# A change to a kernel

A Trainium2 kernel in Tile. Each change is traced through the code before it is run; then its result is given, and at the end why.

## The inputs

The reference program's inputs, by name, type and shape:

~~~text
L0_attn_x: float32 [2, 2048, 256]
L0_attn_lambdas: float32 [6, 1, 1, 256]
L0_attn_k_A: float32 [256, 64]
L0_attn_k_B: float32 [64, 256]
L0_attn_g_A: float32 [256, 128]
L0_attn_g_B: float32 [128, 256]
L0_attn_w_A: float32 [256, 64]
L0_attn_w_B: float32 [64, 256]
L0_attn_w_miu: float32 [1, 1, 256]
L0_attn_a_A: float32 [256, 64]
L0_attn_a_B: float32 [64, 256]
L0_attn_a_time: float32 [1, 1, 256]
L0_attn_x_A: float32 [256, 192]
L0_attn_x_B: float32 [6, 32, 256]
L0_attn_x_miu: float32 [1, 1, 256]
L0_attn_x_time: float32 [4, 64]
L0_attn_gn_gamma: float32 [256]
L0_attn_gn_beta: float32 [256]
L0_attn_rW: float32 [256, 256]
L0_attn_kW: float32 [256, 256]
L0_attn_vW: float32 [256, 256]
L0_attn_oW: float32 [256, 256]
L0_ffn_wi: float32 [1024, 256]
L0_ffn_bi: float32 [1024]
L0_ffn_wo: float32 [256, 1024]
L0_ffn_bo: float32 [256]
L0_ffn_lora_A: float32 [8, 16, 256]
L0_ffn_lora_B: float32 [8, 1024, 16]
L0_ffn_gate_w: float32 [8, 256]
L0_ffn_gate_b: float32 [8]
~~~

## The kernel

This version passes the check below.

~~~python
import heapq
import math
from contextlib import ExitStack
import concourse.bass as bass
import concourse.tile as tile
from concourse import mybir
from concourse.masks import make_identity
from concourse._compat import with_exitstack
F32 = mybir.dt.float32
U8 = mybir.dt.uint8
AF = mybir.ActivationFunctionType
ALU = mybir.AluOpType
AX = mybir.AxisListType
P = 128
B, T, C = 2, 2048, 256
H, HS = 4, 64
DFF, E, R = 1024, 8, 16
L = 64
SUP = 256
NK = SUP // (B * L)
NCH = SUP // L
LEVELS = [1, 2, 4, 8, 16, 32]
LMAX = LEVELS[-1]
LN_EPS = 1e-5
GN_EPS = 1e-5 * H
DW = 66
LOG_TINY = -87.3365
CV = {"lam": 0, "x_miu": 6, "w_miu": 7, "a_time": 8, "x_time": 9}
@with_exitstack
def timemix_gated_by_lora_experts(ctx: ExitStack, tc: tile.TileContext, a: dict, out: bass.AP):
    nc = tc.nc
    PS = bass.MemoryType.PSUM
    const = ctx.enter_context(tc.tile_pool(name="const", bufs=1))
    wp = ctx.enter_context(tc.tile_pool(name="weights", bufs=1))
    hold = ctx.enter_context(tc.tile_pool(name="hold", bufs=1))
    sb2 = ctx.enter_context(tc.tile_pool(name="sb2", bufs=2))
    sb1 = ctx.enter_context(tc.tile_pool(name="sb1", bufs=1))
    ps_f = ctx.enter_context(tc.tile_pool(name="ps_f", bufs=4, space=PS))
    ps_inv = ctx.enter_context(tc.tile_pool(name="ps_inv", bufs=1, space=PS))
    ps_ch = ctx.enter_context(tc.tile_pool(name="ps_ch", bufs=1, space=PS))
    def psf(name):
        return ps_f.tile([P, 512], F32, tag="f", name=name)
    def t512(tag, name, bufs=None):
        return sb2.tile([P, 2, SUP], F32, tag=tag, name=name, bufs=bufs)
    ET = mybir.EngineType
    ctx.enter_context(tc.manual_schedule(engines={ET.PE, ET.DVE, ET.Activation, ET.Pool}))
    matmul = nc.tensor.matmul
    def transpose(out, in_):
        nc.tensor.transpose(out, in_, ident)
    xin = a["x"].rearrange("(b n k p) c -> b n p k c", b=B, k=NK, p=L)
    xout = out.rearrange("b (n k p) c -> b n p k c", k=NK, p=L)
    NBLK = B * T // SUP
    xs_t = {}
    def half(b):
        return slice(L * b, L * b + L)
    def load_x(i):
        if i < NBLK and i not in xs_t:
            t = sb2.tile([P, NK, C], F32, tag="x", name=f"x{i}", bufs=6)
            for b in range(B):
                nc.sync.dma_start(out=t[half(b)], in_=xin[b, i])
            xs_t[i] = t
    load_x(0)
    TURNS = 12
    AT = {
        "stats": 6.6, "root_x": 10.45, "inv_x": 10.49, "xn": 10.7, "xTp": 11.65, "dx": 11.7, "xm": 11.8, "lgp": 0.4,
        "mixp": 0.42, "top": 1.5, "gt": 2.2, "rank": 2.7, "ex": 3.2, "vsum": 3.7, "mix12": 2.3, "mix04": 3.4,
        "mix35": 4.3, "rp": 4.4, "wkp": 5.4, "vp": 6.4, "kp": 7.4, "ssp": 8.4, "dec": 8.7, "ggp": 9.4,
        "root_k": 10.45, "kn": 10.6, "av": 10.9, "rk": 11.9, "bop": 12.5, "eye": -0.2, "query2": 1.7, "key2": 1.72,
        "query4": 3.7, "key4": 3.72, "query8": 5.7, "key8": 5.72, "query16": 7.7, "key16": 7.72, "query32": 9.7,
        "key32": 9.72, "BT0": -0.3, "BT1": 1.4, "ysum": 5.9, "gmean": 6.5, "ysq": 7.8, "gvar": 8.6, "root_y": 10.45,
        "inv_y": 10.5, "scale": 10.8, "gp": 11.8, "ygp": 12.85, "op": 13.6, "la": -0.9, "first": 0.4, "last": 0.95,
    }
    PROFILE = [1, 1, 0.7, 1, 0.7, 1.2, 1.2, 0.8, 1.2, 1.8, 1, 1]
    cvec = const.tile([P, 2, 10], F32, name="cvec")
    nc.sync.dma_start(out=cvec, in_=a["cvec"].rearrange("(m p) j -> p m j", p=P))
    gateb = const.tile([P, E], F32, name="gateb")
    nc.sync.dma_start(out=gateb, in_=a["gate_b"].partition_broadcast(P))
    def weight(name, rows=P):
        src = a[name]
        k, n = src.shape[0] // rows, src.shape[1]
        t = wp.tile([rows, k, n], F32, name=f"w_{name}")
        nc.sync.dma_start(out=t, in_=src.rearrange("(k p) n -> p k n", p=rows))
        return t
    lgT = weight("lgT")
    xA = weight("x_A")
    xB = weight("x_B", 96)
    rWT = weight("rWT")
    lBT = weight("lBT")
    wiT = weight("wiT")
    load_x(1)
    vWT = weight("vWT")
    gA = weight("g_A")
    wkA = weight("wkA")
    aA = weight("a_A")
    aB = wp.tile([P, C], F32, name="w_a_B")
    for b in range(2):
        nc.sync.dma_start(out=aB[half(b)], in_=a["a_B"])
    kWT = weight("kWT")
    wkB = weight("wkB")
    woT = weight("woT")
    gB = weight("g_B")
    oWT = weight("oWT")
    biT = const.tile([P, DFF // P], F32, name="biT")
    nc.sync.dma_start(out=biT, in_=a["bi"].rearrange("(k p) -> p k", p=P), allow_slow_non_contiguous=True)
    gamma = const.tile([P, C], F32, name="gamma")
    nc.sync.dma_start(out=gamma, in_=a["gn_gamma"].partition_broadcast(P))
    beta = const.tile([P, C], F32, name="beta")
    nc.sync.dma_start(out=beta, in_=a["gn_beta"].partition_broadcast(P))
    bo2 = const.tile([P, C], F32, name="bo2")
    nc.sync.dma_start(out=bo2, in_=a["bo"].partition_broadcast(P))
    ident = const.tile([P, P], F32, name="ident")
    make_identity(nc, ident)
    eye = const.tile([P, L], F32, name="eye")
    for b in range(B):
        nc.vector.tensor_copy(eye[half(b)], ident[half(b), half(b)])
    ones = const.tile([P, P], F32, name="ones")
    nc.gpsimd.memset(ones, 1.0)
    lower = const.tile([P, E, E], F32, name="lower")
    nc.gpsimd.memset(lower, 1.0)
    nc.gpsimd.affine_select(out=lower, in_=lower, compare_op=ALU.is_gt, fill=0.0, base=0,
                            pattern=[[1, E], [-1, E]], channel_multiplier=0)
    mask = const.tile([P, len(LEVELS), LMAX], U8, name="mask")
    maskT = const.tile([P, len(LEVELS), LMAX], U8, name="maskT")
    def constants():
        at = -TURNS + 2.96
        yield at
        for t in STbuf:
            nc.gpsimd.memset(t, 0.0)
        for t in Dbuf + M1buf:
            nc.vector.memset(t, 0.0)
            at += 1
            yield at
        nc.vector.tensor_scalar(bo2, bo2, 2.0, None, ALU.mult)
        nc.gpsimd.memset(xtsel, 0.0)
        for c in range(2):
            for par in range(2):
                rows = slice(64 * par, 64 * par + 64)
                nc.vector.tensor_copy(xtsel[rows, c, 2 * c + par : 2 * c + par + 1],
                                      cvec[rows, c, CV["x_time"] : CV["x_time"] + 1])
        for m, second in ((mask, 0), (maskT, 1)):
            mf = hold.tile([P, len(LEVELS) * LMAX], F32, name=f"mf{second}")
            nc.gpsimd.memset(mf, 1.0)
            for li, h in enumerate(LEVELS):
                n, lo = LMAX // h, second * h
                for b in range(B):
                    mv = mf[half(b), li * LMAX : (li + 1) * LMAX].rearrange("p (n h) -> p n h", h=h)
                    nc.gpsimd.affine_select(out=mv, in_=mv, compare_op=ALU.is_ge, fill=0.0, base=-lo,
                                            pattern=[[-2 * h, n], [0, h]], channel_multiplier=1)
                    nc.gpsimd.affine_select(out=mv, in_=mv, compare_op=ALU.is_ge, fill=0.0, base=lo + h - 1,
                                            pattern=[[2 * h, n], [0, h]], channel_multiplier=-1)
                if li % 3 == 2:
                    at += 0.5
                    yield at
            nc.vector.tensor_copy(m, mf.rearrange("p (l c) -> p l c", c=LMAX))
    def mask_of(m, li, h, k):
        n = LMAX // h
        v = m[:, li, :].rearrange("p (n h) -> p n h", h=h)
        return v.unsqueeze(1).broadcast_to([P, k, n, h])
    def runs(ap, h, which):
        d = len(ap.shape)
        if d == 2:
            return ap.rearrange("p (n w h) -> p n w h", w=2, h=h)[:, :, which, :]
        return ap.rearrange("p m (n w h) -> p m n w h", w=2, h=h)[:, :, :, which, :]
    xtsel = const.tile([P, 2, H], F32, name="xtsel")
    def cv(name, c, j=0):
        k = CV[name] + j
        return cvec[:, c, k : k + 1]
    Dbuf = [hold.tile([P, 2, 8 * NK, DW], F32, name=f"D{j}") for j in range(2)]
    M1buf = [hold.tile([P, NK * H, L], F32, name=f"M1_{j}") for j in range(2)]
    STbuf = [hold.tile([P, 2, B, L], F32, name=f"ST_{j}") for j in range(2)]
    first = hold.tile([P, 2, NCH, L], F32, name="first")
    nc.gpsimd.memset(first, 0.0)
    xT_last = [first]
    data = {}
    state = [0]
    count = {"M1": 0}
    def take(bufs, kind):
        count[kind] += 1
        return bufs[count[kind] % len(bufs)]
    TILES = 0.2
    def norm(i):
        base = TURNS * (i - 2)
        yield base
        load_x(i + 1)
        yield base + AT["stats"]
        q = data[i] = {}
        xt = q["x"] = xs_t.pop(i)
        st = sb1.tile([P, NK, 6], F32, tag="bst", name=f"bst{i}")
        mv = sb1.tile([P, NK, 2], F32, tag="bmv", name=f"bmv{i}")
        for k in range(NK):
            nc.vector.bn_stats(st[:, k, :], xt[:, k, :])
        for k in range(NK):
            nc.vector.bn_aggr(mv[:, k, :], st[:, k, :])
        off = sb1.tile([P, NK], F32, tag="off", name=f"off{i}")
        nc.vector.tensor_scalar(off, mv[:, :, 0], -1.0, None, ALU.mult)
        rstd = sb1.tile([P, NK], F32, tag="rstd", name=f"rstd{i}")
        nc.vector.tensor_scalar(rstd, mv[:, :, 1], LN_EPS, None, ALU.add)
        yield base + AT["root_x"]
        nc.scalar.activation(rstd, rstd, AF.Sqrt)
        yield base + AT["inv_x"]
        nc.vector.reciprocal(rstd, rstd)
        nc.gpsimd.tensor_mul(off, off, rstd)
        yield base + AT["xn"]
        xn = sb1.tile([P, NK, C], F32, tag="xn", name=f"xn{i}")
        for k in range(NK):
            nc.scalar.activation(xn[:, k, :], xt[:, k, :], AF.Identity, scale=rstd[:, k : k + 1],
                                 bias=off[:, k : k + 1])
        yield base + AT["xTp"]
        xTp = psf(f"xTp{i}").rearrange("p (c t) -> p c t", c=2)
        for c in range(2):
            for k in range(NK):
                transpose(xTp[:, c, k * P : (k + 1) * P], xn[:, k, c * P : (c + 1) * P])
        xT = q["xT"] = sb2.tile([P, 2, SUP], F32, tag="xT", name=f"xT{i}", bufs=3)
        nc.scalar.copy(xT, xTp)
        yield base + AT["dx"]
        dx = q["dx"] = sb1.tile([P, 2, SUP], F32, tag="dx", name=f"dx{i}")
        xj = xT.rearrange("p c (j t) -> p c j t", t=L)
        dj = dx.rearrange("p c (j t) -> p c j t", t=L)
        xm_, dm = xT.rearrange("p c (j t) -> p (c j) t", t=L), dx.rearrange("p c (j t) -> p (c j) t", t=L)
        nc.gpsimd.tensor_sub(dm[:, :, 1:], xm_[:, :, 0 : L - 1], xm_[:, :, 1:])
        nc.gpsimd.tensor_sub(dj[:, :, B:, 0:1], xj[:, :, 0 : NCH - B, L - 1 : L], xj[:, :, B:, 0:1])
        before = xT_last[0]
        nc.gpsimd.tensor_sub(dj[:, :, 0:B, 0:1], before[:, :, NCH - B :, L - 1 : L], xj[:, :, 0:B, 0:1])
        xT_last[0] = xj
        yield base + AT["xm"]
        xm = q["xm"] = sb1.tile([P, 2, SUP], F32, tag="xm", name=f"xm{i}")
        for c in range(2):
            nc.vector.scalar_tensor_tensor(xm[:, c, :], dx[:, c, :], cv("x_miu", c), xTp[:, c, :],
                                           ALU.mult, ALU.add)
    def front(i):
        base = TURNS * (i - 1)
        yield base + AT["lgp"]
        q = data[i]
        xT, xm, dx = q["xT"], q["xm"], q["dx"]
        lgp = psf(f"lgp{i}")[:, : NK * (P + E)].rearrange("p (k r) -> p k r", k=NK)
        for k in range(NK):
            for c in range(2):
                matmul(lgp[:, k, :], xT[:, c, k * P : (k + 1) * P], lgT[:, c, :], start=(c == 0), stop=(c == 1))
        low = q["low"] = sb2.tile([P, NK, P], F32, tag="low", name=f"low{i}", bufs=3)
        nc.scalar.copy(low, lgp[:, :, 0:P])
        lg = sb1.tile([P, NK, E], F32, tag="lg", name=f"lg{i}")
        nc.vector.tensor_tensor(lg, lgp[:, :, P:], gateb.unsqueeze(1).broadcast_to([P, NK, E]), ALU.add)
        yield base + AT["mixp"]
        mixp = psf(f"mixp{i}").rearrange("p (m t) -> p m t", m=2)
        for m in range(2):
            for c in range(2):
                matmul(mixp[:96, m, :], xA[:, c, m * 96 : (m + 1) * 96], xm[:, c, :],
                       start=(c == 0), stop=(c == 1))
        mix = sb1.tile([96, 2, SUP], F32, tag="mix", name=f"mix{i}")
        nc.scalar.activation(mix, mixp[:96], AF.Tanh)
        q["mix"] = mix
        yield base + AT["top"]
        mx = sb1.tile([P, NK], F32, tag="mx", name=f"mx{i}")
        nc.vector.tensor_reduce(mx, lg, AX.X, ALU.max)
        for k in range(NK):
            nc.vector.tensor_scalar(lg[:, k, :], lg[:, k, :], mx[:, k : k + 1], LOG_TINY,
                                    ALU.subtract, ALU.max)
        ex = sb1.tile([P, NK, E], F32, tag="ex", name=f"ex{i}")
        ey = sb1.tile([P, NK, E], F32, tag="ey", name=f"ey{i}")
        nc.scalar.activation(ex, lg, AF.Sigmoid)
        nc.scalar.activation(ey, lg, AF.Sigmoid, scale=-1.0)
        gt = sb1.tile([P, NK, E, E], F32, tag="gt", name=f"gt{i}")
        eq = sb1.tile([P, NK, E, E], F32, tag="eq", name=f"eq{i}")
        nc.gpsimd.tensor_sub(eq, lg.unsqueeze(2).broadcast_to([P, NK, E, E]), lg.unsqueeze(3).broadcast_to([P, NK, E, E]))
        yield base + AT["gt"]
        nc.vector.tensor_scalar(gt, eq, 0.0, None, ALU.is_gt)
        nc.vector.tensor_scalar(eq, eq, 0.0, None, ALU.is_equal)
        nc.gpsimd.tensor_mul(eq, eq, lower.unsqueeze(1).broadcast_to([P, NK, E, E]))
        nc.gpsimd.tensor_add(gt, gt, eq)
        yield base + AT["rank"]
        rank = sb1.tile([P, NK, E], F32, tag="rank", name=f"rank{i}")
        nc.vector.tensor_reduce(rank, gt, AX.X, ALU.add)
        oh = q["oh"] = sb2.tile([P, NK, 2, E], F32, tag="oh", name=f"oh{i}")
        for s in range(2):
            nc.vector.tensor_scalar(oh[:, :, s, :], rank, float(s), None, ALU.is_equal)
        yield base + AT["ex"]
        nc.vector.reciprocal(ey, ey)
        nc.gpsimd.tensor_mul(ex, ex, ey)
        chosen = sb1.tile([P, NK, E], F32, tag="chosen", name=f"chosen{i}")
        nc.vector.tensor_scalar(chosen, rank, 2.0, None, ALU.is_lt)
        nc.gpsimd.tensor_mul(chosen, chosen, ex)
        yield base + AT["vsum"]
        den = sb1.tile([P, NK], F32, tag="den", name=f"den{i}")
        nc.vector.tensor_reduce(den, ex, AX.X, ALU.add)
        nc.vector.reciprocal(den, den)
        vsum = q["vsum"] = sb2.tile([P, NK], F32, tag="vsum", name=f"vsum{i}", bufs=5)
        nc.vector.tensor_reduce(vsum, chosen, AX.X, ALU.add)
        nc.gpsimd.tensor_mul(vsum, vsum, den)
    def mixes(i):
        base = TURNS * (i - 1)
        yield base + AT["mix12"]
        q = data[i]
        xT, dx = q["xT"], q["dx"]
        mix = q["mix"]
        def mixed(*groups):
            mp = [psf(f"miu{i}_{g}").rearrange("p (c t) -> p c t", c=2) for g in groups]
            for c in range(2):
                for g, p in zip(groups, mp):
                    r0, m = 32 * (g % 3), g // 3
                    matmul(p[:, c, :], xB[r0 : r0 + 32, m, c * P : (c + 1) * P], mix[r0 : r0 + 32, m, :],
                           start=True, stop=True)
            xds = []
            for g, p in zip(groups, mp):
                xd = t512("ta", f"xd{i}_{g}", 6)
                for c in range(2):
                    nc.vector.scalar_tensor_tensor(xd[:, c, :], p[:, c, :], cv("lam", c, g), dx[:, c, :],
                                                   ALU.add, ALU.mult)
                nc.gpsimd.tensor_add(xd, xd, xT)
                xds.append(xd)
            return xds
        def project(w, src, name):
            p = psf(name).rearrange("p (c t) -> p c t", c=2)
            for co in range(2):
                for c in range(2):
                    matmul(p[:, co, :], w[:, c, co * P : (co + 1) * P], src[:, c, :],
                           start=(c == 0), stop=(c == 1))
            return p
        AR = q["AR"] = sb2.tile([P, 2, 516], F32, tag="AR", name=f"AR{i}")
        BK = q["BK"] = sb2.tile([P, 2, 2 * SUP], F32, tag="BK", name=f"BK{i}")
        rv = AR[:, 1, 1:513].rearrange("p (c t) -> p c t", c=2)
        av = AR[:, 0, 0:512].rearrange("p (c t) -> p c t", c=2)
        bv = BK[:, 0, :].rearrange("p (c t) -> p c t", c=2)
        kv = BK[:, 1, :].rearrange("p (c t) -> p c t", c=2)
        xw, xk = mixed(1, 2)
        yield base + AT["mix04"]
        xr, xa = mixed(0, 4)
        yield base + AT["mix35"]
        xv, xg = mixed(3, 5)
        yield base + AT["rp"]
        nc.scalar.copy(rv, project(rWT, xr, f"rp{i}"))
        yield base + AT["wkp"]
        wkp = psf(f"wkp{i}")[:, :SUP]
        for c in range(2):
            for j, src in ((0, xw), (1, xk)):
                matmul(wkp[half(j), :], wkA[:, c, half(j)], src[:, c, :], start=(c == 0), stop=(c == 1))
        wk = sb1.tile([P, SUP], F32, tag="wk", name=f"wk{i}")
        nc.scalar.activation(wk, wkp, AF.Tanh)
        aap = psf(f"aap{i}")[:, :P]
        for c in range(2):
            for j in range(2):
                matmul(aap[half(j), :], aA[:, c, :], xa[:, c, j * P : (j + 1) * P], start=(c == 0), stop=(c == 1))
        aa = sb1.tile([P, P], F32, tag="aa", name=f"aa{i}")
        nc.scalar.copy(aa, aap)
        yield base + AT["vp"]
        vp = psf(f"vp{i}").rearrange("p (k c) -> p k c", k=NK)
        for k in range(NK):
            for c in range(2):
                matmul(vp[:, k, :], xv[:, c, k * P : (k + 1) * P], vWT[:, c, :],
                       start=(c == 0), stop=(c == 1))
        V = q["V"] = sb2.tile([P, NK, C], F32, tag="V", name=f"V{i}")
        nc.scalar.copy(V, vp)
        yield base + AT["kp"]
        kp = ps_ch.tile([P, 2, 512], F32, tag="ch", name=f"kp{i}")
        for co in range(2):
            for c in range(2):
                matmul(kp[:, co, 0:SUP], kWT[:, c, co * P : (co + 1) * P], xk[:, c, :], start=(c == 0), stop=False)
        zp = psf(f"zp{i}").rearrange("p (c t) -> p c t", c=2)
        for co in range(2):
            for dst, j in ((zp[:, co, :], 0), (kp[:, co, 0:SUP], 1)):
                matmul(dst, wkB[half(j), 0, co * P : (co + 1) * P], wk[half(j), :], start=(j == 0), stop=True)
        agp = [psf(f"agp{i}")[:, 0 : 2 * P].rearrange("p (c t) -> p c t", c=2), kp[:, :, SUP : SUP + P]]
        for co in range(2):
            for j in range(2):
                matmul(agp[j][:, co, :], aB[half(j), co * P : (co + 1) * P], aa[half(j), :], start=True, stop=True)
        kp = kp[:, :, 0:SUP]
        ksq = sb1.tile([P, 2, SUP], F32, tag="ksq", name=f"ksq{i}")
        nc.scalar.activation(ksq, kp, AF.Square)
        dec = q["dec"] = sb2.tile([P, 2 * SUP], F32, tag="dec", name=f"dec{i}")
        dec3 = dec.rearrange("p (c t) -> p c t", c=2)
        for co in range(2):
            nc.scalar.activation(dec3[:, co, :], zp[:, co, :], AF.Sigmoid, bias=cv("w_miu", co))
        ag = sb1.tile([P, 2, SUP], F32, tag="ag", name=f"ag{i}")
        for j in range(2):
            for co in range(2):
                nc.scalar.activation(ag[:, co, j * P : (j + 1) * P], agp[j][:, co, :], AF.Sigmoid,
                                     bias=cv("a_time", co))
        kraw = sb1.tile([P, 2, SUP], F32, tag="kraw", name=f"kraw{i}")
        nc.scalar.copy(kraw, kp)
        yield base + AT["ssp"]
        ssp = psf(f"ssp{i}")[:, :SUP]
        for c in range(2):
            matmul(ssp, ones, ksq[:, c, :], start=(c == 0), stop=(c == 1))
        rn = sb1.tile([P, SUP], F32, tag="rn", name=f"rn{i}")
        nc.vector.tensor_scalar(rn, ssp, 1e-24, None, ALU.max)
        nc.vector.reciprocal(rn, rn)
        yield base + AT["dec"]
        nc.vector.tensor_scalar(dec, dec, 2.0**-114, math.exp(-0.5), ALU.max, ALU.mult)
        yield base + AT["ggp"]
        ggp = psf(f"ggp{i}")[:, :SUP]
        for c in range(2):
            matmul(ggp, gA[:, c, :], xg[:, c, :], start=(c == 0), stop=(c == 1))
        gg = q["gg"] = sb2.tile([P, SUP], F32, tag="gg", name=f"gg{i}", bufs=3)
        nc.scalar.activation(gg, ggp, AF.Tanh)
        yield base + AT["root_k"]
        nc.scalar.activation(rn, rn, AF.Sqrt)
        sq = t512("ta", f"sq{i}", 6)
        nc.scalar.activation(sq, dec3, AF.Sqrt)
        yield base + AT["kn"]
        kn = t512("ta", f"kn{i}", 6)
        nc.gpsimd.tensor_mul(kn, kraw, rn.unsqueeze(1).broadcast_to([P, 2, SUP]))
        nc.gpsimd.tensor_mul(kv, kn, sq)
        yield base + AT["av"]
        nc.scalar.mul(av, kn, -1.0)
        nc.vector.scalar_tensor_tensor(bv, ag, 2.0, kn, ALU.mult, ALU.mult)
        yield base + AT["rk"]
        rk = t512("ta", f"rk{i}", 6)
        nc.gpsimd.tensor_mul(rk, kn, rv)
        yield base + AT["bop"]
        bop = psf(f"bop{i}")[:, : NK * H].rearrange("p (k h) -> p k h", h=H)
        for k in range(NK):
            for c in range(2):
                matmul(bop[:, k, :], rk[:, c, k * P : (k + 1) * P], xtsel[:, c, :],
                       start=(c == 0), stop=(c == 1))
        bon = q["bon"] = sb2.tile([P, NK * H], F32, tag="bon", name=f"bon{i}", bufs=3)
        nc.vector.tensor_copy(bon, bop.rearrange("p k h -> p (k h)"))
    def levels(i):
        base = TURNS * i
        yield base + AT["eye"]
        q = data[i]
        AR, BK = q["AR"], q["BK"]
        D = q["D"] = Dbuf[i % 2]
        X = sb1.tile([P, NK * H, L], F32, tag="X", name=f"X{i}")
        Z = q["Z"] = sb2.tile([P, NK * H, L], F32, tag="Z", name=f"Z{i}")
        def blocks():
            for k in range(NK):
                for pair in range(2):
                    for b in range(B):
                        for par in range(2):
                            yield k, pair, b, par, half(par), ((pair * NK + k) * B + b) * L
        def products(li, h):
            levp = [psf(f"lev{i}_{h}_{par}").rearrange("p (m q n h) -> p m q n h", m=4 * NK, q=2, h=h)
                    for par in range(2)]
            for key in range(2):
                for k, pair, b, par, rows, c0 in blocks():
                    matmul(levp[par][half(b), (k * 2 + pair) * 2 + key], BK[rows, key, c0 : c0 + L],
                           runs(AR[rows, :, c0 : c0 + L], h, 1), start=True, stop=True)
            return levp
        def take_products(li, h, levp):
            for par in range(2):
                nc.vector.copy_predicated(
                    runs(D[:, par, :, 0:L], h, 1), mask_of(mask, li, h, 8 * NK),
                    levp[par].rearrange("p m q n h -> p (m q) n h"))
        def last_queries():
            lp = [psf(f"last{i}_{par}")[:, 0 : 4 * NK].unsqueeze(2) for par in range(2)]
            for key in range(2):
                for k, pair, b, par, rows, c0 in blocks():
                    matmul(lp[par][half(b), (k * 2 + pair) * 2 + key, :], BK[rows, key, c0 : c0 + L],
                           AR[rows, 1, c0 + L : c0 + L + 1], start=True, stop=True)
            for par in range(2):
                nc.vector.tensor_copy(
                    D[:, par].rearrange("p (m q) v -> p m q v", q=2)[:, :, 1, L : L + 1], lp[par])
        def decay_on(h):
            np_ = SUP // h
            bpv = q["bp"].rearrange("p (n w) -> p n w", w=2)
            first = bpv[:, :, 0:1].unsqueeze(1).broadcast_to([P, 2, np_, h])
            second = bpv[:, :, 1:2].unsqueeze(1).broadcast_to([P, 2, np_, h])
            if h > 1:
                yield TURNS * i + AT[f"query{h}"]
            qa = runs(AR[:, :, 0 : 2 * SUP], h, 1)
            nc.vector.tensor_tensor(qa, qa, first, ALU.mult)
            if h > 1:
                yield TURNS * i + AT[f"key{h}"]
            ka = runs(BK, h, 0)
            nc.gpsimd.tensor_mul(ka, ka, second)
            nbp = sb2.tile([P, np_], F32, tag=f"bp{2 * h}", name=f"bp{i}_{2 * h}", bufs=3 if h == LMAX else 1)
            nc.gpsimd.tensor_mul(nbp, bpv[:, :, 0], bpv[:, :, 1])
            q["bp"] = nbp
        def each():
            for e in range(H):
                for k in range(NK):
                    for b in range(B):
                        yield e, k, b, k * H + e
        def inv_tile(name):
            t = ps_inv.tile([P, NK, 512], F32, tag="inv", name=name).rearrange("p k (e v) -> p (k e) v", e=H)
            return t[:, :, 0:LMAX], t[:, :, LMAX : LMAX + L]
        def by_run(t, h):
            return t.rearrange("p m (n h) -> p m n h", h=h)
        def first_inverse():
            nt = ps_inv.tile([P, 2, 512], F32, tag="inv", name=f"n{i}")[:, :, 0 : NK * 2 * LMAX]
            nt = nt.rearrange("p z (m n) -> p z m n", n=LMAX)
            for k, pair, b, par, rows, c0 in blocks():
                matmul(nt[half(b), par, k * 2 + pair, :], AR[rows, 0, c0 : c0 + L],
                       runs(BK[rows, 0, c0 : c0 + L], 1, 0).squeeze(2), start=True, stop=True)
            for par in range(2):
                xv = X.rearrange("p (m z) (n w) -> p z m n w", z=2, w=2)[:, par, :, :, 0]
                nc.vector.copy_predicated(xv, maskT[:, 0, :].unsqueeze(1).broadcast_to([P, NK * 2, LMAX]),
                                          nt[:, par])
        def transposed(zt):
            for e, k, b, m in each():
                matmul(zt[half(b ^ k), m], X[half(b), m, :], eye[half(b)], start=True, stop=True)
        def inverse1(li, h, m1):
            m1 = by_run(m1, h)
            for e, k, b, m in each():
                matmul(m1[half(b ^ k), m], D[half(b), e % 2, (k * 2 + e // 2) * 4, 0:L],
                       runs(X[half(b), m, :], h, 0), start=True, stop=True)
        def inverse2(li, h, xp):
            xp, M1 = by_run(xp, h), q["M1"]
            for e, k, b, m in each():
                matmul(xp[half(b), m], Z[half(b ^ k), m, :], runs(M1[half(b ^ k), m, :], h, 0),
                       start=True, stop=True)
        def take_inverse(li, h, xp):
            nc.vector.copy_predicated(runs(X, h, 0), mask_of(maskT, li, h, NK * H), by_run(xp, h))
        def last_inverse(li, h, zp):
            zp, M1 = by_run(zp, h), q["M1"]
            for e, k, b, m in each():
                matmul(zp[half(b), m], M1[half(b), m, :], runs(Z[half(b), m, :], h, 1),
                       start=True, stop=True)
            nc.vector.copy_predicated(runs(Z, h, 1), mask_of(mask, li, h, NK * H), zp)
        q["bp"] = q["dec"]
        nc.gpsimd.tensor_copy(X, eye.unsqueeze(1).broadcast_to([P, NK * H, L]))
        yield base + TILES
        levp = products(0, 1)
        first_inverse()
        yield from decay_on(1)
        take_products(0, 1, levp)
        yield base + 1 + TILES
        levp = products(1, 2)
        zt = inv_tile(f"zt{i}_1")[1]
        transposed(zt)
        nc.scalar.copy(Z, zt)
        take_products(1, 2, levp)
        yield from decay_on(2)
        for li, h in list(enumerate(LEVELS))[1:]:
            yield base + 2 * li + TILES
            m1, zt = inv_tile(f"m1p{i}_{h}")
            inverse1(li, h, m1)
            if h > 2:
                transposed(zt)
            M1 = q["M1"] = take(M1buf, "M1")
            nc.scalar.copy(runs(M1, h, 0), by_run(m1, h))
            if h > 2:
                nc.scalar.copy(Z, zt)
            yield base + 2 * li + 1 + TILES
            if h < LMAX:
                levp = products(li + 1, 2 * h)
                xp = inv_tile(f"x{i}_{h}")[0]
                inverse2(li, h, xp)
                take_inverse(li, h, xp)
                take_products(li + 1, 2 * h, levp)
                yield from decay_on(2 * h)
            else:
                last_queries()
                lastr = AR[:, 1, 1:513].rearrange("p (m t) -> p m t", t=L)[:, :, L - 1 : L]
                last_inverse(li, h, inv_tile(f"z{i}_{h}")[0])
                nc.gpsimd.tensor_tensor(lastr, lastr, q["bp"].unsqueeze(2), ALU.mult)
    def chunks(i):
        base = TURNS * (i + 1)
        yield base - 1 + TILES
        q = data[i]
        AR, BK, V, xt = q["AR"], q["BK"], q["V"], q["x"]
        D, Z = q["D"], q["Z"]
        bpk = q["bp"].rearrange("p (a k b) -> p a k b", a=2, k=NK)
        Y = sb2.tile([P, NK, C], F32, tag="Y", name=f"Y{i}")
        YS = sb1.tile([P, NK, C], F32, tag="YS", name=f"YS{i}")
        BT = [None] * NK
        def of_head(ap, e):
            return ap[:, e * L : (e + 1) * L]
        def pair_matrix(k, b, par, pair, key, query):
            return D[half(b), par, ((k * 2 + pair) * 2 + key) * 2 + query, query : query + L]
        def ch_tile(name):
            return ps_ch.tile([P, 2, 512], F32, tag="ch", name=name)
        def by_pair(ap):
            return ap.rearrange("p z (a j) -> p z a j", a=2)
        def like(ap):
            return ap.rearrange("p (a z j) -> p z a j", a=2, z=2)
        def keys_by_token(k):
            BTp = psf(f"BTp{i}_{k}").rearrange("p (a y s) -> p a y s", a=2, y=2)
            for pair in range(2):
                c0 = (pair * NK + k) * B * L
                for key in range(2):
                    transpose(BTp[:, pair, key, :], BK[:, key, c0 : c0 + P])
            BT[k] = sb2.tile([P, 2, 2, P], F32, tag="BT", name=f"BT{i}_{k}")
            nc.scalar.copy(BT[k], BTp)
        KH = NK * H
        def heads(t):
            return t.rearrange("p k (h j) -> p (k h) j", j=HS)
        def per_head(t):
            return t.unsqueeze(2).broadcast_to([P, KH, HS])
        def bonus():
            bonb = q["bonb"] = sb1.tile([P, NK, C], F32, tag="bonb", name=f"bonb{i}")
            nc.gpsimd.tensor_mul(heads(bonb), heads(V), per_head(q["bon"]))
            nc.gpsimd.tensor_add(bonb, bonb, beta.unsqueeze(1).broadcast_to([P, NK, C]))
        rvp = ch_tile(f"rvp{i}")[:, :, 0:C]
        for k in range(NK):
            for e in range(H):
                for b in range(B):
                    matmul(of_head(rvp[half(b ^ k), k], e), pair_matrix(k, b, e % 2, e // 2, 1, 0),
                           of_head(V[half(b), k, :], e), start=True, stop=True)
        RV = sb1.tile([P, NK, C], F32, tag="RV", name=f"RV{i}")
        nc.scalar.copy(RV, rvp)
        yield base + AT["BT0"]
        keys_by_token(0)
        for k in range(NK):
            yield base + 3 * k + TILES
            S = STbuf[state[0] % 2]
            Sn = STbuf[(state[0] + 1) % 2]
            state[0] += 1
            sa = ch_tile(f"sa{i}_{k}")
            for query, flip in ((0, k), (1, 0)):
                dst = by_pair(sa[:, :, query * P : (query + 1) * P])
                for pair in range(2):
                    for b in range(B):
                        for par in range(2):
                            c0 = ((pair * NK + k) * B + b) * L + query
                            matmul(dst[half(b ^ flip), par, pair, :], AR[half(par), query, c0 : c0 + L],
                                   S[half(par), pair, b, :], start=True, stop=True)
            rhs = sb1.tile([P, C], F32, tag="rhs", name=f"rhs{i}_{k}")
            nc.vector.tensor_tensor(like(rhs), by_pair(sa[:, :, 0:P]), like(RV[:, k, :]), ALU.add)
            nc.scalar.copy(like(YS[:, k, :]), by_pair(sa[:, :, P : 2 * P]))
            yield base + 3 * k + 1 + TILES
            up = ch_tile(f"up{i}_{k}")[:, 0, 0:C]
            for e in range(H):
                for b in range(B):
                    matmul(of_head(up[half(b)], e), Z[half(b ^ k), k * H + e, :], of_head(rhs[half(b ^ k)], e),
                           start=True, stop=True)
            U = sb1.tile([P, C], F32, tag="U", name=f"U{i}_{k}")
            nc.scalar.copy(U, up)
            if k == 0:
                yield base + AT["BT1"]
                keys_by_token(1)
                bonus()
            yield base + 3 * k + 2 + TILES
            uv = ch_tile(f"uv{i}_{k}")
            sp = by_pair(uv[:, :, 0:P])
            for pair in range(2):
                for key, val in ((1, V[:, k, :]), (0, U)):
                    for par in range(2):
                        for b in range(B):
                            matmul(sp[half(par), b, pair, :], BT[k][half(b), pair, key, half(par)],
                                   of_head(val[half(b)], 2 * pair + par), start=(key == 1), stop=(key == 0))
            yp = uv[:, :, P : P + C]
            for e in range(H):
                for key, val in ((1, V[:, k, :]), (0, U)):
                    for b in range(B):
                        matmul(of_head(yp[half(b), b], e), pair_matrix(k, b, e % 2, e // 2, key, 1),
                               of_head(val[half(b)], e), start=(key == 1), stop=(key == 0))
            for pair in range(2):
                for b in range(B):
                    nc.vector.scalar_tensor_tensor(Sn[:, pair, b, :], S[:, pair, b, :], bpk[:, pair, k, b : b + 1],
                                                   sp[:, b, pair, :], ALU.mult, ALU.add)
            for b in range(B):
                nc.scalar.copy(Y[half(b), k, :], yp[half(b), b])
        yield base + AT["ysum"]
        nc.gpsimd.tensor_add(Y, Y, YS)
        yield base + AT["gmean"]
        gmean = sb1.tile([P, KH], F32, tag="gmean", name=f"gmean{i}")
        nc.vector.tensor_reduce(gmean, heads(Y), AX.X, ALU.add)
        nc.vector.scalar_tensor_tensor(heads(Y), per_head(gmean), -1.0 / HS, heads(Y), ALU.mult, ALU.add)
        yield base + AT["ysq"]
        ysq = t512("tc", f"ysq{i}")
        nc.scalar.activation(ysq, Y, AF.Square)
        yield base + AT["gvar"]
        gvar = sb1.tile([P, KH], F32, tag="gvar", name=f"gvar{i}")
        nc.vector.tensor_reduce(gvar, heads(ysq), AX.X, ALU.add)
        nc.vector.tensor_scalar(gvar, gvar, 1.0 / HS, GN_EPS, ALU.mult, ALU.add)
        yield base + AT["root_y"]
        nc.scalar.activation(gvar, gvar, AF.Sqrt)
        yield base + AT["inv_y"]
        nc.vector.reciprocal(gvar, gvar)
        for k in range(NK):
            for e in range(H):
                y = of_head(Y[:, k, :], e)
                nc.scalar.mul(y, y, gvar[:, k * H + e : k * H + e + 1])
        yield base + AT["scale"]
        nc.gpsimd.tensor_mul(Y, Y, gamma.unsqueeze(1).broadcast_to([P, NK, C]))
        nc.gpsimd.tensor_add(Y, Y, q["bonb"])
        yield base + AT["gp"]
        gp = psf(f"gp{i}").rearrange("p (k c) -> p k c", k=NK)
        for k in range(NK):
            matmul(gp[:, k, :], q["gg"][:, k * P : (k + 1) * P], gB[:, 0, :], start=True, stop=True)
        nc.vector.tensor_tensor(Y, Y, gp, ALU.mult)
        yield base + AT["ygp"]
        ygp = psf(f"ygp{i}").rearrange("p (c t) -> p c t", c=2)
        for c in range(2):
            for k in range(NK):
                transpose(ygp[:, c, k * P : (k + 1) * P], Y[:, k, c * P : (c + 1) * P])
        yg = t512("tc", f"yg{i}")
        nc.scalar.copy(yg, ygp)
        yield base + AT["op"]
        op = psf(f"op{i}").rearrange("p (k c) -> p k c", k=NK)
        for k in range(NK):
            for c in range(2):
                matmul(op[:, k, :], yg[:, c, k * P : (k + 1) * P], oWT[:, c, :],
                       start=(c == 0), stop=(c == 1))
        gate = q["gate"]
        for k in range(NK):
            nc.vector.scalar_tensor_tensor(gate[:, k, :], op[:, k, :], q["vsum"][:, k : k + 1], gate[:, k, :],
                                           ALU.mult, ALU.mult)
        nc.gpsimd.tensor_add(xt, xt, gate)
        for b in range(B):
            nc.sync.dma_start(out=xout[b, i], in_=xt[half(b)])
        del data[i]
    def experts(i):
        parts = experts_at(i)
        yield next(parts)
        q = data[i]
        xT, oh, vsum = q["xT"], q["oh"], q["vsum"]
        la = t512("tf", f"la{i}").rearrange("p k (s r) -> p k s r", s=2)
        for s in range(2):
            nc.gpsimd.tensor_tensor(
                la[:, :, s, :].rearrange("p k (e r) -> p k e r", r=R),
                q["low"].rearrange("p k (e r) -> p k e r", r=R),
                oh[:, :, s, :].unsqueeze(3).broadcast_to([P, NK, E, R]), ALU.mult)
        yield next(parts)
        latp = psf(f"latp{i}").rearrange("p (s t) -> p s t", s=2)
        for s in range(2):
            for k in range(NK):
                transpose(latp[:, s, k * P : (k + 1) * P], la[:, k, s, :])
        lat = t512("tf", f"lat{i}")
        nc.scalar.copy(lat, latp)
        hT = sb1.tile([P, DFF // P, SUP], F32, tag="hT", name=f"hT{i}")
        for f in range(DFF // P):
            yield next(parts)
            fc = slice(f * P, (f + 1) * P)
            basep = psf(f"basep{i}_{f}")[:, :SUP]
            for c in range(2):
                matmul(basep, wiT[:, c, fc], xT[:, c, :], start=(c == 0), stop=(c == 1))
            bs = sb2.tile([P, SUP], F32, tag="base", name=f"base{i}_{f}")
            nc.scalar.activation(bs, basep, AF.Identity, bias=biT[:, f : f + 1])
            yield next(parts)
            lop = psf(f"lop{i}_{f}").rearrange("p (s t) -> p s t", s=2)
            matmul(lop, lBT[:, 0, fc], lat, start=True, stop=True)
            hs = sb2.tile([P, 2, SUP], F32, tag="hs", name=f"hs{i}_{f}")
            nc.vector.tensor_tensor(hs, lop, bs.unsqueeze(1).broadcast_to([P, 2, SUP]), ALU.add)
            nc.scalar.activation(hs, hs, AF.Relu)
            nc.gpsimd.tensor_add(hT[:, f, :], hs[:, 0, :], hs[:, 1, :])
        gate = q["gate"] = t512("gate", f"gate{i}", 3)
        for k in range(NK):
            fop = None
            for fs in range(0, DFF // P, 4):
                yield next(parts)
                fop = fop if fs else psf(f"fop{i}_{k}")[:, :C]
                for f in range(fs, fs + 4):
                    matmul(fop, hT[:, f, k * P : (k + 1) * P], woT[:, f, :],
                           start=(f == 0), stop=(f == DFF // P - 1))
            nc.vector.tensor_tensor(gate[:, k, :], fop, bo2, ALU.add)
        yield next(parts)
        sg = t512("tf", f"sg{i}")
        for k in range(NK):
            nc.scalar.activation(sg[:, k, :], gate[:, k, :], AF.Sigmoid, scale=vsum[:, k : k + 1])
        nc.gpsimd.tensor_mul(gate, gate, sg)
    COSTS = [0, 256] + [512, 512] * (DFF // P) + [1024] * 4 + [0]
    SHARES = [0.8] + [0.914] * (NBLK - 1) + [0.9, 0.6]
    def experts_at(i):
        done = 0
        for n, cost in enumerate(COSTS):
            p, w = i + done / sum(COSTS), -1
            while w < NBLK and p >= SHARES[w + 1]:
                p -= SHARES[w + 1]
                w += 1
            p *= sum(PROFILE) / SHARES[w + 1]
            j = 0
            while j < TURNS - 1 and p >= PROFILE[j]:
                p -= PROFILE[j]
                j += 1
            at = TURNS * w + j + AT["first"] + (AT["last"] - AT["first"]) * min(p / PROFILE[j], 1.0)
            at = max(at, TURNS * (i - 1) + 5.0)
            yield at if n else at + AT["la"]
            done += cost
    parts = [constants()]
    for i in range(NBLK):
        parts += [norm(i), front(i), mixes(i), levels(i), chunks(i), experts(i)]
    queue = [(next(g), n) for n, g in enumerate(parts)]
    heapq.heapify(queue)
    while queue:
        at, n = queue[0]
        after = next(parts[n], None)
        if after is None:
            heapq.heappop(queue)
        else:
            assert after >= at, (n, at, after)
            heapq.heapreplace(queue, (after, n))
def kernel(**inputs):
    import numpy as np
    import concourse.bacc as bacc
    from concourse.bass_utils import run_bass_kernel_spmd
    g = {k[3:]: np.asarray(v) for k, v in inputs.items()}
    at = {k[5:]: v for k, v in g.items() if k.startswith("attn_")}
    ff = {k[4:]: v for k, v in g.items() if k.startswith("ffn_")}
    flat = {
        "x": at["x"].reshape(B * T, C),
        "cvec": np.stack([*at["lambdas"].reshape(6, C), at["x_miu"].reshape(C), at["w_miu"].reshape(C),
                          at["a_time"].reshape(C), at["x_time"].reshape(C)], axis=1),
        "x_A": at["x_A"],
        "x_B": at["x_B"].reshape(192, C),
        "rWT": at["rW"].T, "kWT": at["kW"].T, "vWT": at["vW"].T, "oWT": at["oW"].T,
        "wkA": np.concatenate([at["w_A"], at["k_A"]], axis=1),
        "wkB": np.concatenate([at["w_B"], at["k_B"]], axis=0),
        "a_A": at["a_A"], "a_B": at["a_B"], "g_A": at["g_A"], "g_B": at["g_B"],
        "gn_gamma": at["gn_gamma"], "gn_beta": at["gn_beta"],
        "lgT": np.concatenate([ff["lora_A"].reshape(E * R, C), ff["gate_w"]], axis=0).T, "gate_b": ff["gate_b"],
        "lBT": ff["lora_B"].transpose(0, 2, 1).reshape(E * R, DFF),
        "wiT": ff["wi"].T, "bi": ff["bi"], "woT": ff["wo"].T, "bo": ff["bo"],
    }
    nc = bacc.Bacc("TRN2", target_bir_lowering=False, num_devices=1)
    arrays, args = {}, {}
    for name, v in flat.items():
        v = np.ascontiguousarray(v)
        arrays[f"in_{name}"] = v
        args[name] = nc.dram_tensor(f"in_{name}", v.shape, mybir.dt.from_np(v.dtype), kind="ExternalInput").ap()
    out = nc.dram_tensor("out_0", (B, T, C), F32, kind="ExternalOutput").ap()
    with tile.TileContext(nc) as tc:
        timemix_gated_by_lora_experts(tc, args, out)
    r = run_bass_kernel_spmd(nc, [arrays], core_ids=[0])
    return r.results[0]["out_0"]
~~~

## The check

Each version is built for the chip and then run in the instruction-level simulator with its race detector on. The run must end, and the outputs must be finite and agree with the reference within bounds. A version can fail by a data race, a semaphore race, a deadlock, NaN or inf, wrong values, a read of memory that it has not written, or a refusal by the build. The simulator fills memory that was never written with NaN and refuses most reads of bytes that still belong to an earlier tile. Tile gives a tile its slot at its first write; tiles of one tag take their slots in the order in which the code first writes them, while other ready work may be reordered; a deadlock over slots is found when the kernel is built. The race detector takes semaphore waits and drains, with what follows from them, as order. Queue order serves between TensorE's matmuls and transposes, except in the row-tile case below; on another engine it does not order a compute instruction's write after an earlier compute instruction's read, whatever the distance. It also counts as data races, when nothing orders them, two engines on one PSUM bank and 32-partition quadrant, reads included; two matmuls from different row tiles of one tiling mode into one bank and quadrant; and two Pool instructions in which different Q7 cores both read or both write the same 16 partitions, the cores being counted from each operand's start partition. A wait on an engine's compute instruction covers its earlier compute instructions. Most reads of SBUF or PSUM bytes last written under another tensor's name are refused, padding included.

## Change 1, to the kernel above

~~~diff
--- before.py
+++ after.py
@@ -286,6 +286,16 @@
         vsum = q["vsum"] = sb2.tile([P, NK], F32, tag="vsum", name=f"vsum{i}", bufs=5)
         nc.vector.tensor_reduce(vsum, chosen, AX.X, ALU.add)
         nc.gpsimd.tensor_mul(vsum, vsum, den)
+    def bonus_sums(i):
+        q = data[i]
+        bop = psf(f"bop{i}")[:, : NK * H].rearrange("p (k h) -> p k h", h=H)
+        for k in range(NK):
+            for c in range(2):
+                for j in range(2):
+                    matmul(bop[half(j), k, :], q["rk"][:, c, k * P + j * L : k * P + (j + 1) * L], xtsel[:, c, :],
+                           start=(c == 0), stop=(c == 1))
+        bon = q["bon"] = sb2.tile([P, NK * H], F32, tag="bon", name=f"bon{i}", bufs=3)
+        nc.vector.tensor_copy(bon, bop.rearrange("p k h -> p (k h)"))
     def mixes(i):
         base = TURNS * (i - 1)
         yield base + AT["mix12"]
@@ -341,6 +351,8 @@
                 matmul(aap[half(j), :], aA[:, c, :], xa[:, c, j * P : (j + 1) * P], start=(c == 0), stop=(c == 1))
         aa = sb1.tile([P, P], F32, tag="aa", name=f"aa{i}")
         nc.scalar.copy(aa, aap)
+        if i:
+            bonus_sums(i - 1)
         yield base + AT["vp"]
         vp = psf(f"vp{i}").rearrange("p (k c) -> p k c", k=NK)
         for k in range(NK):
@@ -403,16 +415,12 @@
         nc.scalar.mul(av, kn, -1.0)
         nc.vector.scalar_tensor_tensor(bv, ag, 2.0, kn, ALU.mult, ALU.mult)
         yield base + AT["rk"]
-        rk = t512("ta", f"rk{i}", 6)
+        rk = sb1.tile([P, 2, SUP], F32, tag="rk", name=f"rk{i}")
         nc.gpsimd.tensor_mul(rk, kn, rv)
-        yield base + AT["bop"]
-        bop = psf(f"bop{i}")[:, : NK * H].rearrange("p (k h) -> p k h", h=H)
-        for k in range(NK):
-            for c in range(2):
-                matmul(bop[:, k, :], rk[:, c, k * P : (k + 1) * P], xtsel[:, c, :],
-                       start=(c == 0), stop=(c == 1))
-        bon = q["bon"] = sb2.tile([P, NK * H], F32, tag="bon", name=f"bon{i}", bufs=3)
-        nc.vector.tensor_copy(bon, bop.rearrange("p k h -> p (k h)"))
+        q["rk"] = rk
+        if i == NBLK - 1:
+            yield base + AT["bop"]
+            bonus_sums(i)
     def levels(i):
         base = TURNS * i
         yield base + AT["eye"]
@@ -500,12 +508,19 @@
                        start=True, stop=True)
         def take_inverse(li, h, xp):
             nc.vector.copy_predicated(runs(X, h, 0), mask_of(maskT, li, h, NK * H), by_run(xp, h))
-        def last_inverse(li, h, zp):
-            zp, M1 = by_run(zp, h), q["M1"]
-            for e, k, b, m in each():
-                matmul(zp[half(b), m], M1[half(b), m, :], runs(Z[half(b), m, :], h, 1),
-                       start=True, stop=True)
-            nc.vector.copy_predicated(runs(Z, h, 1), mask_of(mask, li, h, NK * H), zp)
+        def last_inverse(h, zp):
+            M1 = q["M1"]
+            for par in range(2):
+                for k in range(NK):
+                    for pair, b in ((0, 0), (1, 1), (0, 1), (1, 0)):
+                        m = k * H + 2 * pair + par
+                        matmul(zp[half(b ^ pair), pair, k, par, :], M1[half(b), m, :], Z[half(b), m, h : 2 * h],
+                               start=True, stop=True)
+            Zv = Z.rearrange("p (k a z) v -> p k a z v", k=NK, a=2)
+            for b in range(B):
+                for pair in range(2):
+                    c = b ^ pair
+                    nc.vector.tensor_copy(Zv[L * b : L * b + h, :, pair, :, h : 2 * h], zp[L * c : L * c + h, pair])
         q["bp"] = q["dec"]
         nc.gpsimd.tensor_copy(X, eye.unsqueeze(1).broadcast_to([P, NK * H, L]))
         yield base + TILES
@@ -541,7 +556,8 @@
             else:
                 last_queries()
                 lastr = AR[:, 1, 1:513].rearrange("p (m t) -> p m t", t=L)[:, :, L - 1 : L]
-                last_inverse(li, h, inv_tile(f"z{i}_{h}")[0])
+                zp = ps_inv.tile([P, 2, 512], F32, tag="inv", name=f"z{i}_{h}")[:, :, 0 : NK * 2 * h]
+                last_inverse(h, zp.rearrange("p a (k z v) -> p a k z v", k=NK, z=2))
                 nc.gpsimd.tensor_tensor(lastr, lastr, q["bp"].unsqueeze(2), ALU.mult)
     def chunks(i):
         base = TURNS * (i + 1)
@@ -581,8 +597,8 @@
             nc.gpsimd.tensor_mul(heads(bonb), heads(V), per_head(q["bon"]))
             nc.gpsimd.tensor_add(bonb, bonb, beta.unsqueeze(1).broadcast_to([P, NK, C]))
         rvp = ch_tile(f"rvp{i}")[:, :, 0:C]
-        for k in range(NK):
-            for e in range(H):
+        for e in range(H):
+            for k in range(NK):
                 for b in range(B):
                     matmul(of_head(rvp[half(b ^ k), k], e), pair_matrix(k, b, e % 2, e // 2, 1, 0),
                            of_head(V[half(b), k, :], e), start=True, stop=True)
@@ -608,13 +624,17 @@
             nc.vector.tensor_tensor(like(rhs), by_pair(sa[:, :, 0:P]), like(RV[:, k, :]), ALU.add)
             nc.scalar.copy(like(YS[:, k, :]), by_pair(sa[:, :, P : 2 * P]))
             yield base + 3 * k + 1 + TILES
-            up = ch_tile(f"up{i}_{k}")[:, 0, 0:C]
-            for e in range(H):
-                for b in range(B):
-                    matmul(of_head(up[half(b)], e), Z[half(b ^ k), k * H + e, :], of_head(rhs[half(b ^ k)], e),
-                           start=True, stop=True)
+            up = ch_tile(f"up{i}_{k}")[:, :, 0:P]
+            for par in range(2):
+                for pair in range(2):
+                    for b in range(B):
+                        e = 2 * pair + par
+                        matmul(up[half(b ^ pair), pair, par * L : (par + 1) * L], Z[half(b ^ k), k * H + e, :],
+                               of_head(rhs[half(b ^ k)], e), start=True, stop=True)
             U = sb1.tile([P, C], F32, tag="U", name=f"U{i}_{k}")
-            nc.scalar.copy(U, up)
+            nc.scalar.copy(U[:, 0:P], up[:, 0, :])
+            for b in range(B):
+                nc.scalar.copy(U[half(b), P:C], up[half(1 - b), 1, :])
             if k == 0:
                 yield base + AT["BT1"]
                 keys_by_token(1)
@@ -628,18 +648,21 @@
                         for b in range(B):
                             matmul(sp[half(par), b, pair, :], BT[k][half(b), pair, key, half(par)],
                                    of_head(val[half(b)], 2 * pair + par), start=(key == 1), stop=(key == 0))
-            yp = uv[:, :, P : P + C]
-            for e in range(H):
+            yp = uv[:, :, P : 2 * P]
+            for par in range(2):
                 for key, val in ((1, V[:, k, :]), (0, U)):
-                    for b in range(B):
-                        matmul(of_head(yp[half(b), b], e), pair_matrix(k, b, e % 2, e // 2, key, 1),
-                               of_head(val[half(b)], e), start=(key == 1), stop=(key == 0))
+                    for pair, b in ((0, 0), (1, 1), (0, 1), (1, 0)):
+                        e = 2 * pair + par
+                        matmul(yp[half(b ^ pair), b, par * L : (par + 1) * L],
+                               pair_matrix(k, b, par, pair, key, 1), of_head(val[half(b)], e),
+                               start=(key == 1), stop=(key == 0))
             for pair in range(2):
                 for b in range(B):
                     nc.vector.scalar_tensor_tensor(Sn[:, pair, b, :], S[:, pair, b, :], bpk[:, pair, k, b : b + 1],
                                                    sp[:, b, pair, :], ALU.mult, ALU.add)
-            for b in range(B):
-                nc.scalar.copy(Y[half(b), k, :], yp[half(b), b])
+            for pair in range(2):
+                for b in range(B):
+                    nc.scalar.copy(Y[half(b), k, pair * P : (pair + 1) * P], yp[half(b ^ pair), b, :])
         yield base + AT["ysum"]
         nc.gpsimd.tensor_add(Y, Y, YS)
         yield base + AT["gmean"]
~~~

### Trace

1. Hunks.
- a. New `bonus_sums(i)`: `bop` (tag "f") written as 64-column halves from `q["rk"]`, copied to `bon` (bufs=3).
- b. `mixes(i)` calls `bonus_sums(i - 1)` at `AT["wkp"]`.
- c. `rk` moves from tag "ta" to sb1 tag "rk"; the last block calls `bonus_sums(i)` itself.
- d/e. `last_inverse`: new `zp` layout in tag "inv" (2 banks), reordered matmuls, four `tensor_copy` in place of `copy_predicated`.
- f. `rvp` loops swapped (e outer, k inner).
- g. `up` spread over both banks of "ch"; three copies into `U`.
- h. `yp` narrowed to columns 128..255, new loop order, four copies into `Y`.

2. Timing of a–c. `rk(i)` is written at 12(i-1)+11.9. `bonus_sums(i)` runs in `mixes(i+1)` at 12i+5.4, and `rk(i+1)` is written at 12i+11.9, so the single slot is read before the next write. `bonus()` in `chunks(i)` reads `q["bon"]` at 12(i+1)+1.4, later than 12i+5.4. `del data[i]` comes at 12(i+1)+13.6. For i=15, `mixes(15)` sums block 14 at 173.4 and block 15 at 180.5. `xtsel` is filled near turn -5; its first use is at 5.4. `rk` adds 2 KiB per partition; the total cannot be formed reliably here. Every block gets its `bon` before use.

3. Accumulation in `bop`. For k=0: c=0 starts partitions 0..63 (quadrants 0,1), then partitions 64..127 (quadrants 2,3); c=1 adds to each. The Trainium skill, page "PSUM — Partial Sum Buffer", says a start clears the written-bits of the whole bank only on the quadrants that matmul writes. j=1's start therefore leaves j=0's bits set. k=1 starts after k=0 has stopped. All K=128, one row tile. Sums are intact.

4. `last_inverse`, values. h=32, li=5: `mask` keeps partitions p (within a half) with p-64n ≥ 0 and p ≤ 31, n=0 only, so rows 0..31 of each half. The copies write `L*b : L*b+32`, columns 32..63, which equals `runs(Z, 32, 1)`. `Zv` index k*4+2*pair+par equals `m`. The source half `c = b ^ pair`, bank `pair`, is where the matmul for (pair, b) wrote. Copies move 32 partitions between starts 0 and 64, one PSUM input each. The data mapping matches the old one.

5. `last_inverse`, banks and row tiles. Row tile is b (operands start at 64b); bank is `pair`; output half is b^pair.
- (0,0): row 0, bank 0, half 0.
- (1,1): row 64, bank 1, half 0.
- (0,1): row 64, bank 0, half 1.
- (1,0): row 0, bank 1, half 1.
Each bank and half sees one row tile only, on every par and k. No collision inside this tile.

6. `rvp`. Bank k, half b^k, row tile b: (bank 0, half 0) row 0, (bank 0, half 1) row 64, (bank 1, half 1) row 0, (bank 1, half 0) row 64. Each matmul starts and stops alone, so order does not alter values.

7. `up`. Row tile b^k, bank `pair`, half b^pair. With k fixed, bank and half fix b, hence one row tile. Columns: pair 0 gives heads 0,1 in `U[:, 0:128]` with half b; pair 1 gives heads 2,3 from `up[half(1 - b), 1, :]` into `U[half(b), 128:256]`. ScalarE copies 64 partitions from start 64 to start 0 and back. All 256 columns of `U` are written on both halves.

8. `yp`, accumulation. Bank is b, half is b^pair. par=0: four starts on (bank 0, half 0), (bank 1, half 0), (bank 1, half 1), (bank 0, half 1), all distinct; then four accumulations; par=1 starts after those stop. `sp` groups have closed earlier, and a start clears bits, not data. `Y[half(b), k, pair*128:...]` takes `yp[half(b ^ pair), b, :]`, heads 2*pair and 2*pair+1 in order. Values agree.

9. `yp` against `sp` in tile `uv`, row tiles. `sp[half(par), b, pair, :]` has operands on `half(b)`: bank b, row tile b, both halves. `yp` for (pair, b) has `pair_matrix` and `val` on `half(b)`: row tile b, bank b. Bank 0 is written only from row 0 and bank 1 only from row 64. This suspicion closes on the index `b` in `yp[half(b ^ pair), b, ...]`.

10. Row tiles across successive tiles of one tag. Tags "ch" and "inv" have bufs=1. `up` writes (bank 0, half 1) from row 64 at k=0; the next tile `uv` writes it from row 0. The first write of `uv` needs the slot released by all accessors of `up`, among them the ScalarE copies, which themselves waited for the `up` matmuls. Each `uv` matmul also overwrites or shares banks those copies read. `sa` to `up`: `sa` is read on both banks by VectorE and ScalarE before release. `zp` follows `m1p` (read by `nc.scalar.copy` of `M1` and `Z`) and precedes `n{i+1}`, released by the four VectorE copies. Semaphore order exists at each handover.

11. Readers of `uv`. VectorE reads `sp[:, b, pair, :]` on all quadrants of bank b; ScalarE then reads `yp` in the same banks. Both belong to one tile, and Tile serializes two engines on one bank of a tensor. Every byte read was written under `uv`: `yp` covers both halves of both banks, columns 128..255. `zp` reads cover rows 0..31 of halves written on 64 partitions. `up[:, 0, :]` is fully written by b=0 and b=1.

12. Slots of tag "f" (bufs=4) at 12i+5.4. In `mixes`, `wkp`, `aap` and `bop` are each read right after their matmuls in trace order. Held across yields at most: `xTp` (11.65 to 11.8), `fop` between its two parts, `levp` across `decay_on(1)`, which does not yield for h=1. At 5.4 only `fop` may be open, plus `bop` needs only `rk` and a slot whose readers were traced earlier. With the manual schedule following trace order, no wait points forward. Tag "ta" loses one tile, which only frees slots.

13. `Z` hazards. The `last_inverse` matmuls read `Z[half(b), m, 32:64]`; the copies overwrite part of it. Those are cross-engine dependencies on one tile, tracked by Tile, and all 16 matmuls are traced before the first copy. The four copies write disjoint regions of `Z`. `up` later reads `Z[half(b ^ k)]`; inverse1 put token half b at `half(b ^ k)`, and `last_inverse` works per half with matching `M1` and `Z` halves as before.

14. Weighing. No certain fault was found. Remaining possibilities: SBUF overflow from the 2 KiB of `rk`, a refusal of partition-shifted copies or of the four-dimensional operands (`Zv` slice has dims k, z, v after fixing pair, three free dims), and a row-tile collision overlooked at a slot handover. The riskiest new access is the `yp` write sharing banks with `sp` under queue order only; the bank index `b` in `yp[half(b ^ pair), b, ...]` closes it. The forecast is a pass.

Verdict before the run: it passes the check (chance of passing: 80 in 100).

### Result

The version passed the check. It also gave the right result on a Trainium2 chip.

## Why change 1 passed

A near version failed with a data race:

~~~text
PsumBankConflict: PSUM bank conflict (core 0): PE WRITE(uv0_0_1691) and the earlier PE WRITE(uv0_0_1691) both use PSUM bank 6, partitions 64-95, and nothing orders them: the earlier instruction is PE instruction #855 and engine PE is only synchronized with PE instructions through #784. PSUM collision: two Tensor Engine matmuls from different row tiles (stationary operands at SBUF partitions 0 and 64, tiling mode 64x64) write the same PSUM bank quadrant (partitions 64-127 and 64-127) without ordering. The PE array runs different row tiles of one tiling mode concurrently; on trn2 this is NRT error 1004 (PSUM_COLLISION) at 4 or more fp32 columns per matmul and silently wrong sums at 1-2 columns [cut]
~~~

From that version to this one:

~~~diff
--- before.py
+++ after.py
@@ -654,5 +654,5 @@
                     for pair, b in ((0, 0), (1, 1), (0, 1), (1, 0)):
                         e = 2 * pair + par
-                        matmul(yp[half(b ^ pair), pair, par * L : (par + 1) * L],
+                        matmul(yp[half(b ^ pair), b, par * L : (par + 1) * L],
                                pair_matrix(k, b, par, pair, key, 1), of_head(val[half(b)], e),
                                start=(key == 1), stop=(key == 0))
@@ -661,7 +661,7 @@
                     nc.vector.scalar_tensor_tensor(Sn[:, pair, b, :], S[:, pair, b, :], bpk[:, pair, k, b : b + 1],
                                                    sp[:, b, pair, :], ALU.mult, ALU.add)
-            nc.scalar.copy(Y[:, k, 0:P], yp[:, 0, :])
-            for b in range(B):
-                nc.scalar.copy(Y[half(b), k, P:C], yp[half(1 - b), 1, :])
+            for pair in range(2):
+                for b in range(B):
+                    nc.scalar.copy(Y[half(b), k, pair * P : (pair + 1) * P], yp[half(b ^ pair), b, :])
         yield base + AT["ysum"]
         nc.gpsimd.tensor_add(Y, Y, YS)
~~~

The riskiest place is the tile `uv`, where `sp` and the reshaped `yp` share both banks with only TensorE queue order between them. The Trainium skill, page "PSUM — Partial Sum Buffer", states the rule: matmuls from different row tiles may not write one bank and quadrant at once. The message repeats it for tiling mode 64x64.

In `sp[half(par), b, pair, :]` the operands start on `half(b)` and the bank index is `b`, so the first bank takes row 0 only and the second takes row 64 only. The passing line `yp[half(b ^ pair), b, ...]` keeps that mapping, since `pair_matrix` and `val` also sit on `half(b)`.

The near version wrote `yp[half(b ^ pair), pair, ...]`. Among themselves these writes are clean, but (0,1) writes the first bank, partitions 64-127, from row 64, where `sp` with par=1, b=0 wrote from row 0. Case (1,0) writes the second bank, partitions 64-127, from row 0, after `sp` from row 64. The message names `uv0_0`, partitions 64-127 and operands at 0 and 64; since the `sp` writes are clean among themselves and so are the `yp` writes, the pair is an `sp` write and one of these two. The same `pair`-as-bank layout holds in `up` and `zp`, because no other matmul group writes those tiles. The copies into `Y` differ only to follow the layout.

The trace in hindsight. The forecast was right. Step 9 decided it: it compared `yp` with `sp` by bank and row tile and closed on the index `b`, the line that separates this version from the failing one. Steps 5 to 7 did the same count for `zp`, `rvp` and `up`. Step 13 was loose in one name: `transposed` puts token half b of `Z` at `half(b ^ k)`, while `inverse1` does so for `M1`. Step 2 left the SBUF total unformed, and step 10 rested on Tile's slot release for order at each handover. The result settles these, along with step 14's doubts about the 2 KiB of `rk`, the partition-shifted copies and the `Zv` operand: the version built, ran without a race and was right on the chip.

To carry over. When a change re-lays 64x64 matmul outputs in a PSUM tile, list bank, partition half and operand start partition for every matmul group that writes the tile, the unchanged groups included. With only queue order between them, each bank and quadrant must see one row tile per tiling mode.
